# A change to a kernel

A Trainium2 kernel in raw Bass. Each change is traced through the code before it is run; then its result is given, and at the end why.

## The inputs

From the reference program:

~~~python
kernel_name = 'mk_gnn_ffn_d1_gnn_r8_d09e81'
~~~

The reference program's inputs, by name, type and shape:

~~~text
x: float32 [384, 1024]
src: int32 [6144]
dst: int32 [6144]
edge_type_5: int32 [6144]
L0_gnn_edge_type_weights: float32 [4]
L0_gnn_wq: float32 [1024, 1024]
L0_gnn_bq: float32 [1024]
L0_gnn_wk: float32 [1024, 1024]
L0_gnn_bk: float32 [1024]
L0_gnn_wv: float32 [1024, 1024]
L0_gnn_bv: float32 [1024]
L0_gnn_wiq: float32 [1024, 1024]
L0_gnn_biq: float32 [1024]
L0_gnn_wik: float32 [1024, 1024]
L0_gnn_bik: float32 [1024]
L0_gnn_wiv: float32 [1024, 1024]
L0_gnn_biv: float32 [1024]
L0_gnn_wo: float32 [1024, 1024]
L0_gnn_bo: float32 [1024]
L0_ffn_ln_g: float32 [1024]
L0_ffn_ln_b: float32 [1024]
L0_ffn_router_w: float32 [1024, 8]
L0_ffn_eg: float32 [8, 1024]
L0_ffn_eb: float32 [8, 1024]
L0_ffn_W1: float32 [8, 1024, 512]
L0_ffn_b1: float32 [8, 512]
L0_ffn_W2: float32 [8, 1024, 512]
L0_ffn_b2: float32 [8, 512]
L0_ffn_Wo: float32 [8, 512, 1024]
L0_ffn_bo: float32 [8, 1024]
~~~

## The kernel

This version passes the check below. Parts that the changes do not touch are left out, as marked.

~~~python
from contextlib import ExitStack, contextmanager
import numpy as np
import concourse.bass as bass
from concourse import mybir
from concourse.alu_op_type import AluOpType as ALU
F32 = mybir.dt.float32
F32R = mybir.dt.float32r
F16 = mybir.dt.float16
I32 = mybir.dt.int32
U32 = mybir.dt.uint32
ACT = mybir.ActivationFunctionType
AX = mybir.AxisListType.X
P = 128
N = 384
NT = N // P
D = 1024
KT = D // P
# ... lines 18 to 22 left out
NE = 8
# ... lines 24 to 26 left out
NEG = -1e30
BIG = 3.0e38
# ... lines 29 to 31 left out
GNN_CHUNKS = 7 * 4
# ... lines 33 to 36 left out
def expert_order():
    order = []
# ... lines 39 to 53 left out
FIRST = GNN_CHUNKS + 5
# ... lines 55 to 61 left out
def gnn_ffn(nc, x, src, dst, ety, srcb, dstb, ew, wg, bcols, bo, lng, lnb, lnbc_in, rw, egc, ebc, wf, b1, b2, be, out):
    ctx = ExitStack()
    with ctx:
        def sem(name):
            return ctx.enter_context(nc.semaphore(name))
        def psum(name, shape, dt=F32):
            return ctx.enter_context(nc.psum_tensor(name, shape, dt))
        def sb(stack, name, shape, dt):
            return stack.enter_context(nc.sbuf_tensor(name, shape, dt))
# ... lines 71 to 77 left out
        with gnn:
# ... lines 79 to 86 left out
            k_lo = sb(gnn, "k_lo", [P, KT, N], F32R)
# ... lines 88 to 101 left out
            q_hi = sb(gnn, "q_hi", [P, KT, N], F32R)
            q_lo = sb(gnn, "q_lo", [P, KT, N], F32R)
            pr = sb(gnn, "pr", [P, 3, 2, NT, N], F32)
        with ExitStack() as ffn:
# ... lines 106 to 113 left out
            xg_hi = sb(ffn, "xg_hi", [P, 2, KT, P], F32R)
            xg_lo = sb(ffn, "xg_lo", [P, 2, KT, P], F32R)
# ... lines 116 to 130 left out
            xf, u = xfb[:, 0:NT, :], xfb[:, NT, :]
            brow = sb(ffn, "brow", [P, 2 * D], F32R)
            with ExitStack() as router:
                xft = sb(router, "xft", [P, KT, P], F32)
            raws += [raw5[:, :], xfb[:, NT - 1:NT + 1, :].rearrange("p a d -> p (a d)")]
# ... lines 136 to 141 stand in the diff
            egb = sb(ffn, "egb", [P, 2, NE, KT], F32)
            selx = sb(ffn, "selx", [P, 3, P], F32R)
            r8 = sb(ffn, "r8", [P, 12, NT, NE], F32)
            r3 = sb(ffn, "r3", [P, 10, NT], F32)
            sels = sb(ffn, "sels", [P, NE], F32)
            sel16 = sb(ffn, "sel16", [P, NT, NE], F16)
            ones16 = sb(ffn, "ones16", [P, P], F16)
            later16 = sb(ffn, "later16", [P, P], F16)
            slots16 = sb(ffn, "slots16", [P, P], F16)
            tok16 = sb(ffn, "tok16", [P, NT], F16)
            slot_tok = sb(ffn, "slot_tok", [P, NE], U32)
            most = sb(ffn, "most", [P, 1], I32)
            over_cols = sb(ffn, "over_cols", [P, 2, KT], F32)
            lnbc, bw = over_cols[:, 0, :], over_cols[:, 1, :]
# ... lines 156 to 163 left out
        ps = psum("ps", [P, 8, CW])
        B = [ps[:, i, :] for i in range(8)]
        raw_ready = [sem(f"raw_ready{s}") for s in range(RAWS)]
        hi_done, lo_done, chunk_used = sem("hi_done"), sem("lo_done"), sem("chunk_used")
        x_in = [sem(f"x_in{t}") for t in range(NT)]
        edges_in, bias_in, keys_in = sem("edges_in"), sem("bias_in"), [sem("keys_in0"), sem("keys_in1")]
        consts_ready = sem("consts_ready")
        stats_ready, rstd_ready, pool_chain = sem("stats_ready"), sem("rstd_ready"), sem("pool_chain")
        normed, x_turned, x_hi, x_lo = sem("normed"), sem("x_turned"), sem("x_hi"), sem("x_lo")
        dve_chain, act_chain = sem("dve_chain"), sem("act_chain")
        bank_hi, group_evacuated = sem("bank_hi"), sem("group_evacuated")
        types_ready, base_filled, base_ready, base_stored = sem("types_ready"), sem("base_filled"), sem("base_ready"), sem("base_stored")
        places_ready, scattered, mask_in = sem("places_ready"), sem("scattered"), sem("mask_in")
        score_ready, score_max, exp_done = sem("score_ready"), sem("score_max"), sem("exp_done")
        inverse_ready, inverse_last = sem("inverse_ready"), sem("inverse_last")
        normalised, normalised_last = sem("normalised"), sem("normalised_last")
        v_act, v_dve = sem("v_act"), sem("v_dve")
        p_turned, at_act, at_dve = sem("p_turned"), sem("at_act"), sem("at_dve")
        attended, o_hi_done, o_lo_done = sem("attended"), sem("o_hi_done"), sem("o_lo_done")
        proj_ready, resid_in = sem("proj_ready"), sem("resid_in")
        stored = sem("stored")
        ffn_in, rows_in, ffn_consts, rows_ready = sem("ffn_in"), sem("rows_in"), sem("ffn_consts"), sem("rows_ready")
        resid_ready, var_ready, fr_ready, z_ready = sem("resid_ready"), sem("var_ready"), sem("fr_ready"), sem("z_ready")
        xf_turned, xft_ready, logits_ready, z_stored = sem("xf_turned"), sem("xft_ready"), sem("logits_ready"), sem("z_stored")
# ... lines 188 to 193 stand in the diff
            sem("x2_clipped"), sem("silu_done"), sem("h_ready"), sem("h_turned"), sem("ht_hi_done"), sem("ht_lo_done"))
        y_ready, y_stored = sem("y_ready"), [sem("y_stored0"), sem("y_stored1")]
        y_rows_in = [[sem(f"y_rows_in{j}_{t}") for t in range(NT)] for j in range(2)]
        last_oh, last_oh_turned, last_oh_ready = sem("last_oh"), sem("last_oh_turned"), sem("last_oh_ready")
        slot_gates, y_half, y_hi_done, y_lo_done = sem("slot_gates"), sem("y_half"), sem("y_hi_done"), sem("y_lo_done")
        rows_scaled, tile_added, last_summed, out_ready = sem("rows_scaled"), sem("tile_added"), sem("last_summed"), sem("out_ready")
        most_ready, over_raw, over_cols_in = sem("most_ready"), [sem(f"over_raw{s}") for s in range(3)], sem("over_cols_in")
        over_w_hi, over_w_lo, over_expert, over_z_in = sem("over_w_hi"), sem("over_w_lo"), sem("over_expert"), sem("over_z_in")
        over_sel, over_turned, over_hi, over_lo = sem("over_sel"), sem("over_turned"), sem("over_hi"), sem("over_lo")
        over_up, over_clipped, over_silu, over_h = sem("over_up"), sem("over_clipped"), sem("over_silu"), sem("over_h")
        over_scaled, over_h_turned, over_h_hi, over_h_lo, over_down, over_added = (
            sem("over_scaled"), sem("over_h_turned"), sem("over_h_hi"), sem("over_h_lo"), sem("over_down"), sem("over_added"))
        over_dve = sem("over_dve")
# ... lines 207 to 222 left out
        last_slots = hi[SLOT[UP_LAST]][:, D:D + 2 * NT * P].rearrange("p (e t s) -> p e t s", e=2, t=NT)
        y_hi = [hi[SLOT[c]][:, 0:D] for c in (UP_LAST, UP_LAST + 1)]
        y_lo = [lo[SLOT[c]][:, 0:D] for c in (UP_LAST, UP_LAST + 1)]
        slot_gate = r3[:, 7, 0:2]
# ... lines 227 to 232 stand in the diff
            if group >= 10:
                return [B[1], B[7], B[3]] if group == 10 else B[4:7]
            return [B[3], B[7], B[0], B[1]] if group % 2 == 0 else [B[2], B[4], B[5], B[6]]
        def wait_evacuated(engine, m):
# ... lines 237 to 249 left out
        def crowded(engine, at_end=None):
# ... lines 251 to 259 left out
        def _(sp):
            xv = x.rearrange("(t p) d -> p t d", p=P)
            for t in range(NT):
                sp.dma_start(xin[:, t, :], xv[:, t, :]).then_inc(x_in[t], 16)
            def load(c):
                if raw_before(c) is not None:
                    wait_lo(sp, raw_before(c))
                srcw = wg[c] if c < GNN_CHUNKS else wf[EXPERT_ORDER[c - GNN_CHUNKS][0], EXPERT_ORDER[c - GNN_CHUNKS][1]]
                sp.dma_start(raws[RAW[c]], srcw).then_inc(raw_ready[RAW[c]], 16)
            for c in range(GNN_CHUNKS):
                load(c)
                if c == 3:
                    sp.wait_ge(base_ready, 1)
                    sp.dma_start(mask_rows, mask8[:, :, :]).then_inc(base_stored, 16)
            sp.wait_ge(score_ready, NT * HEADS)
            for t in range(NT):
                sp.dma_start(xres[:, t, :], xv[:, t, :]).then_inc(resid_in, 16)
            for a, b in ((bob, bo), (lngb, lng), (lnbb, lnb)):
                sp.dma_start(a, b.partition_broadcast(P)).then_inc(resid_in, 16)
            load(GNN_CHUNKS)
            load(GNN_CHUNKS + 1)
            sp.wait_ge(rows_in, 1)
            for a, b in ((rws[:, :, :], rw), (lnbc, lnbc_in), (egb[:, 0, :, :], egc), (egb[:, 1, :, :], ebc)):
                sp.dma_start(a, b).then_inc(ffn_in, 16)
            for r in (0, 32):
                for a, cut in ((b1, slice(0, CW)), (b2, slice(CW, 2 * CW)), (be, slice(D, 2 * D))):
                    sp.dma_start(brow_f[r:r + NE, cut], a).then_inc(ffn_in, 16)
            for c in (GNN_CHUNKS + 2, GNN_CHUNKS + 4, GNN_CHUNKS + 5):
                load(c)
            sp.wait_ge(rows_ready, 1)
            load(GNN_CHUNKS + 3)
            for t in range(NT):
                sp.wait_ge(z_ready, t + 1)
                sp.dma_start(zbuf[t * P:(t + 1) * P, :], xf[:, t, :]).then_inc(z_stored, 16)
                if t == 1:
# ... lines 295 to 301 stand in the diff
            stores = 0
            for c in range(XF_FREE, CHUNKS):
                if stores < LAST[0] and c == min(f0(stores + 2) + 8, CHUNKS - 1):
# ... lines 305 to 311 stand in the diff
                sp.wait_ge(over_sel, e + 1)
                for j in range(EXP_CHUNKS):
                    if j >= 3:
                        sp.wait_ge(over_w_lo, e * EXP_CHUNKS + (j - 2))
                    sp.dma_start(raws[j % 3], wf[bass.ds(e, 1), j].rearrange("o p c -> (o p) c")).then_inc(over_raw[j % 3], 16)
                for j, a in enumerate((egc, ebc)):
                    sp.dma_start(over_cols[:, j, :], a[:, bass.ds(e, 1), :].rearrange("p o k -> p (o k)")).then_inc(over_cols_in, 16)
                for t in range(1, NT):
                    if t > 1:
                        sp.wait_ge(over_turned, e * (NT - 1) + (t - 1))
                    sp.dma_start(xg[:, 1, :], zbuf[t * P:(t + 1) * P, :]).then_inc(over_z_in, 16)
            for n in range(2 * NT):
                rows, cut = slice(n % NT * P, (n % NT + 1) * P), slice(n // NT * CW, (n // NT + 1) * CW)
                sp.wait_ge(out_ready, n + 1)
                sp.dma_start(out[rows, cut], xres[:, n % NT, cut]).then_inc(stored, 16)
            sp.wait_ge(stored, 16 * 2 * NT)
        @block.gpsimd
        def _(pool):
            chain = [0]
            def link(ins):
                chain[0] += 1
                ins.then_inc(pool_chain, 1)
                pool.wait_ge(pool_chain, chain[0])
# ... lines 335 to 343 left out
            link(pool.memset(mask8[:, :, :], NEG))
            for t in range(NT):
                pool.wait_ge(stats_ready, t + 1)
                link(pool.tensor_scalar(rs[:, t:t + 1], mv[:, t, 1:2], EPS, None, ALU.add))
                ins = pool.tensor_tensor(rs[:, 3 + t:4 + t], rs[:, t:t + 1], halfneg, ALU.pow)
                if t < 2:
                    link(ins)
                    link(pool.tensor_tensor(nmr[:, t:t + 1], mv[:, t, 0:1], rs[:, 3 + t:4 + t], ALU.mult))
                    ins = pool.tensor_scalar(nmr[:, t:t + 1], nmr[:, t:t + 1], -1.0, None, ALU.mult)
# ... lines 353 to 369 left out
            pool.memset(ones16[:, :], 1.0).then_inc(ffn_consts, 1)
            link(pool.memset(later16[:, :], 1.0))
            pool.affine_select(out=later16[:, :], in_=later16[:, :], compare_op=ALU.is_gt, fill=0.0, base=0,
                               pattern=[[1, P]], channel_multiplier=-1).then_inc(ffn_consts, 1)
            pool.iota(slots16[:, :], pattern=[[1, P]], base=0, channel_multiplier=0,
                      allow_small_or_imprecise_dtypes=True).then_inc(ffn_consts, 1)
            pool.iota(tok16[:, :], pattern=[[P, NT]], base=0, channel_multiplier=1,
                      allow_small_or_imprecise_dtypes=True).then_inc(ffn_consts, 1)
            pool.iota(r8[:, 10, :, :], pattern=[[0, NT], [-1, NE]], base=NE, channel_multiplier=0,
                      allow_small_or_imprecise_dtypes=True).then_inc(ffn_consts, 1)
            pool.iota(r8[:, 11, :, :], pattern=[[0, NT], [CAP, NE]], base=0, channel_multiplier=0,
                      allow_small_or_imprecise_dtypes=True).then_inc(ffn_consts, 1)
            def add_bias(t):
                pool.tensor_tensor(xres[:, t, :], xres[:, t, :], bob, ALU.add).then_inc(resid_ready, 1)
            for p in range(PAIRS):
                for a in range(2):
                    for i in range(2):
                        if a == 0:
                            pool.wait_ge(inverse_ready, 2 * p + i + 1)
                        pool.tensor_scalar(pr[:, p % 3, a, i, :], pr[:, p % 3, a, i, :], rinv[:, p % 3, i, a:a + 1], None,
                                           ALU.mult).then_inc(normalised, 1)
# ... lines 391 to 397 left out
            for t in range(NT):
# ... lines 399 to 402 left out
                pool.tensor_tensor(fr[:, t, 5:6], fr[:, t, 3:4], fr[:, t, 6:7], ALU.mult).then_inc(fr_ready, 1)
# ... lines 404 to 406 left out
                                        in_offset=bass.IndirectOffsetOnAxis(ap=rows_u[:, j, t:t + 1], axis=0)).then_inc(y_rows_in[j][t], 16)
            def gather_tokens(e, par):
                pool.indirect_dma_start(out=xg[:, par, :], out_offset=None, in_=zbuf[:, :],
# ... lines 410 to 423 stand in the diff
                    pool.wait_ge(xg_lo_done, 2 * e + 2)
                    gather_tokens(e + 2, e % 2)
                if e == NE - 1:
# ... lines 427 to 431 left out
                if e == NE - 1:
# ... lines 433 to 435 left out
                    for n in (4, 5):
                        t, j = GATHERS[n]
                        pool.wait_ge(rows_scaled, n - 3)
                        ins = pool.tensor_tensor(xres[:, t, :], xres[:, t, :], yg[:, YG_SLOT[n], :], ALU.add)
# ... lines 440 to 442 left out
                if 1 <= e < NE - 2:
                    pool.wait_ge(chunk_used, f0(e) + 5)
                    select(e + 2, (e + 2) % 3)
        @block.scalar
        def _(act):
# ... lines 448 to 462 left out
            def link(ins):
                chain[0] += 1
                ins.then_inc(act_chain, 1)
                act.wait_ge(act_chain, chain[0])
            for t in range(2):
                act.wait_ge(rstd_ready, t + 1)
                act.activation(xin[:, t, :], xin[:, t, :], ACT.Identity, scale=rs[:, 3 + t:4 + t], bias=nmr[:, t:t + 1]).then_inc(normed, 1)
# ... lines 470 to 493 left out
            for i in range(12):
# ... lines 495 to 503 left out
                if i == 0:
                    act.wait_ge(bias_in, 32)
                    link(act.activation(ewb[:, 1, :], ewb[:, 0, :], ACT.Abs))
                    link(act.activation(ewb[:, 1, :], ewb[:, 1, :], ACT.Exp, scale=-1.0))
# ... lines 508 to 539 left out
            for t in range(NT):
                if t:
                    act.wait_ge(logits_ready, t)
                for a in range(2):
                    act.wait_ge(xf_turned, 2 * t + a + 1)
                    act.activation(xft[:, 4 * a:4 * a + 4, :].rearrange("p k n -> p (k n)"), B[6 + a], ACT.Copy).then_inc(xft_ready, 1)
                if t:
                    split_hi((30, 32)[t - 1])
                act.wait_ge(fr_ready, 2 * t + 2)
# ... lines 549 to 557 stand in the diff
                        act.wait_ge(dve_scaled, 1)
                        act.sem_inc(xg_scaled, 1)
                        act.activation(xg_hi[:, par, 4:8, :].rearrange("p k n -> p (k n)"), xg[:, par, CW:D], ACT.Copy).then_inc(xg_hi_done, 1)
                        continue
                    act.wait_ge(xg_turned, 2 * e + a + 1)
                    for k in range(4 * a, 4 * a + 4):
                        ins = act.activation(xg[:, par, k * P:(k + 1) * P], B[5 + a][:, (k % 4) * P:(k % 4 + 1) * P],
                                             ACT.Identity, scale=egb[:, 0, e, k:k + 1], bias=egb[:, 1, e, k:k + 1])
                    ins.then_inc(xg_scaled, 1)
                    act.wait_ge(xg_scaled, 2 * e + a + 1)
                    act.activation(xg_hi[:, par, 4 * a:4 * a + 4, :].rearrange("p k n -> p (k n)"), xg[:, par, a * CW:(a + 1) * CW],
                                   ACT.Copy).then_inc(xg_hi_done, 1)
            def silu(e):
                act.wait_ge(x2_clipped, e + 1)
                act.activation(sg[:, :], x2c[:, :], ACT.Silu).then_inc(silu_done, 1)
            def turned_hi(e, par):
# ... lines 574 to 579 stand in the diff
                    turned_hi(e - 1, (e - 1) % 2)
                for k in nxt[0:3]:
                    if k:
                        split_hi(k)
# ... lines 584 to 596 left out
            act.activation(y_hi[0], y[:, 0, :], ACT.Copy, scale=slot_gate[:, 0:1]).then_inc(y_hi_done, 1)
            act.wait_ge(most_ready, 1)
            for n in (4, 5):
                t, j = GATHERS[n]
                act.wait_ge(y_rows_in[j][t], 16)
                act.activation(yg[:, YG_SLOT[n], :], yg[:, YG_SLOT[n], :], ACT.Copy, scale=r3[:, 8 + j, t:t + 1]).then_inc(rows_scaled, 1)
            for half in range(2):
                act.wait_ge(y_half, half + 1)
                act.wait_ge(chunk_used, UP_LAST + 2)
                act.activation(y_hi[1][:, half * CW:(half + 1) * CW], y[:, 1, half * CW:(half + 1) * CW], ACT.Copy,
                               scale=slot_gate[:, 1:2]).then_inc(y_hi_done, 1)
            with crowded(act) as e:
# ... lines 609 to 613 left out
                for t in range(1, NT):
                    step = e * (NT - 1) + t
                    act.wait_ge(over_turned, step)
                    for k in range(KT):
                        ins = act.activation(xg[:, 0, k * P:(k + 1) * P], B[5 + k // 4][:, (k % 4) * P:(k % 4 + 1) * P],
                                             ACT.Identity, scale=over_cols[:, 0, k:k + 1], bias=over_cols[:, 1, k:k + 1])
# ... lines 620 to 627 left out
        def _(dve):
            chain = [0]
            def link(ins):
                chain[0] += 1
                ins.then_inc(dve_chain, 1)
                dve.wait_ge(dve_chain, chain[0])
            def split_lo(c):
                dve.wait_ge(hi_done, c + 1)
                dve.tensor_tensor(lo[SLOT[c]][:, :], raws[RAW[c]], f32(hi[SLOT[c]][:, :]), ALU.subtract).then_inc(lo_done, 1)
# ... lines 637 to 641 left out
            def x_norm(t):
                dve.wait_ge(rstd_ready, t + 1)
                dve.wait_ge(normed, t)
                dve.tensor_scalar(xin[:, t, :], xin[:, t, :], mv[:, t, 0:1], rs[:, 3 + t:4 + t], ALU.subtract, ALU.mult).then_inc(normed, 1)
# ... lines 646 to 698 left out
            def duplicates(q):
# ... lines 700 to 714 left out
                dve.tensor_tensor(bits[:, 1, part], colf[:, 2, part], colf[:, 3, part], ALU.add).then_inc(places_ready, 1)
            def maxima(p, i, heads=(0, 1)):
                if p >= 3 and i == 0:
                    dve.wait_ge(p_turned, 6 * (p - 2))
                for a in heads:
                    n = NT * p + i
                    dve.wait_ge(score_ready, 2 * n + a + 1)
                    dve.tensor_tensor_reduce(out=pr[:, p % 3, a, i, :], in0=SCORES[n % 2][a][:, 0:N], in1=mask8[:, i, :],
                                             scale=-SCALE8, scalar=BIG, op0=ALU.add, op1=ALU.min,
# ... lines 724 to 728 left out
            def normalise_last(p):
                dve.wait_ge(inverse_last, p + 1)
                for a in range(2):
                    dve.tensor_scalar(pr[:, p % 3, a, NT - 1, :], pr[:, p % 3, a, NT - 1, :], rinv[:, p % 3, NT - 1, a:a + 1], None,
                                      ALU.mult).then_inc(normalised_last, 1)
# ... lines 734 to 762 left out
            for p in range(PAIRS + 1):
                if p == 0:
                    inverse(1, 1)
                elif p + 1 < PAIRS:
# ... lines 767 to 781 left out
                if p >= 1:
                    dve.wait_ge(o_hi_done, p)
                    dve.scalar_tensor_tensor(out=t_lo[:, p - 1, :], in0=SUMMED[:, 0:N], scalar=gbias[:, 5, p - 1:p], in1=f32(t_hi[:, p - 1, :]),
                                             op0=ALU.add, op1=ALU.subtract).then_inc(o_lo_done, 1)
                if p == PAIRS - 1:
                    split_lo(OUT_LAST - 2)
            split_lo(OUT_LAST - 1)
            split_lo(OUT_LAST)
            split_lo(GNN_CHUNKS)
# ... lines 791 to 795 left out
            def centre(t, h):
                cut = slice(h * CW, (h + 1) * CW)
                dve.scalar_tensor_tensor(out=u[:, cut], in0=xres[:, t, cut], scalar=fmv[:, t, 0:1], in1=lngb[:, cut],
                                         op0=ALU.subtract, op1=ALU.mult).then_inc(u_ready, 1)
# ... lines 800 to 809 stand in the diff
                v, a, b = fmv[:, t, 1:2], fr[:, t, 2:3], fr[:, t, 0:1]
                link(dve.bn_aggr(fmv[:, t, 0:2], xstat[:, t, :, :].rearrange("p a b -> p (a b)")))
                if t:
                    dve.wait_ge(xf_turned, 2 * t)
                centre(t, 0)
# ... lines 815 to 825 stand in the diff
                                              op0=ALU.mult, op1=ALU.add))
                both_stats(xf[:, t, :], xstat[:, t, :, :], fmv[:, t, 2:4])
                link(dve.tensor_scalar(fr[:, t, 3:4], fmv[:, t, 2:3], -1.0, None, ALU.mult))
                dve.tensor_scalar(fr[:, t, 1:2], fmv[:, t, 3:4], EPS, None, ALU.add).then_inc(var_ready, 1)
                if t == 0:
                    dve.wait_ge(ffn_in, 16 * 10)
                    link(dve.tensor_copy(brow[:, :], brow_f[:, :]))
# ... lines 833 to 872 stand in the diff
                    link(dve.tensor_tensor(tmp[early], oh[early], pos[early], ALU.mult))
                    link(dve.tensor_reduce(r3[:, 5, :], tmp[early], AX, ALU.add))
                    link(dve.tensor_tensor(tmp[early], oh[early], first_row[early], ALU.mult))
                    link(dve.tensor_reduce(r3[:, 6, :], tmp[early], AX, ALU.add))
                    link(dve.scalar_tensor_tensor(out=r3[:, 3 + j, :], in0=r3[:, 5, :], scalar=float(CAP - 1),
                                                  in1=r3[:, 6, :], op0=ALU.min, op1=ALU.add))
                dve.tensor_copy(rows_u[:, :, :], r3[:, 3:5, :]).then_inc(rows_u_ready, 1)
            def gate_columns():
                dve.wait_ge(gates_ready, 1)
                link(dve.tensor_tensor(over_gate, oh1, wide(r3[:, 8, :]), ALU.mult))
                link(dve.tensor_tensor(tmp, oh2, wide(r3[:, 9, :]), ALU.mult))
                link(dve.tensor_tensor(tmp, tmp, over_gate, ALU.add))
                link(dve.scalar_tensor_tensor(out=over_gate, in0=pos, scalar=float(CAP), in1=tmp, op0=ALU.is_ge, op1=ALU.mult))
                link(dve.scalar_tensor_tensor(out=gates, in0=pos, scalar=float(CAP), in1=tmp, op0=ALU.is_lt, op1=ALU.mult))
                for j, oh in enumerate((oh1, oh2)):
                    link(dve.tensor_tensor(tmp[early], oh[early], gates[early], ALU.mult))
                    link(dve.tensor_reduce(r3[:, 8 + j, :], tmp[early], AX, ALU.add))
                dve.tensor_copy(most[:, :], r3[:, 2, 0:1]).then_inc(most_ready, 1)
            def tokens_lo(e, par):
                for a in range(2):
                    half = slice(4 * a, 4 * a + 4)
                    dve.wait_ge(xg_hi_done, 2 * e + a + 1)
                    dve.tensor_tensor(xg_lo[:, par, half, :].rearrange("p k n -> p (k n)"), xg[:, par, a * CW:(a + 1) * CW],
                                      f32(xg_hi[:, par, half, :]).rearrange("p k n -> p (k n)"), ALU.subtract).then_inc(xg_lo_done, 1)
            def hidden_lo(e, par):
                dve.wait_ge(ht_hi_done, e + 1)
                dve.tensor_tensor(ht_lo[:, par, :, :].rearrange("p k n -> p (k n)"), B[2],
                                  f32(ht_hi[:, par, :, :]).rearrange("p k n -> p (k n)"), ALU.subtract).then_inc(ht_lo_done, 1)
            def store_y(e, par):
                dve.wait_ge(chunk_used, f0(e + 1) + 6 if e < NE - 1 else CHUNKS)
                if e >= 2:
                    dve.wait_ge(y_stored[par], 16 * (e // 2))
                dve.tensor_scalar(y[:, par, :].rearrange("p (a n) -> p a n", a=2), ps[:, 3:5, :], 10000.0, -10000.0,
                                  ALU.min, ALU.max).then_inc(y_ready, 1)
            dve.wait_ge(xg_turned, 2)
            for k in range(4, 8):
                ins = dve.tensor_scalar(xg[:, 0, k * P:(k + 1) * P], B[6][:, (k % 4) * P:(k % 4 + 1) * P],
# ... lines 910 to 915 stand in the diff
                nxt = [k if FIRST <= k < CHUNKS else None for k in range(f0(e) + 3, f0(e) + 9)]
                if e:
                    hidden_lo(e - 1, (e - 1) % 2)
                if e >= 2:
                    store_y(e - 2, e % 2)
                if nxt[0]:
                    split_lo(nxt[0])
                if e == NE - 1:
                    wait_lo(dve, UP_LAST)
                    for j in range(2):
                        for t in range(NT):
                            ins = dve.tensor_scalar(last_rows[:, j, t, :], slots16[:, :], posm[:, t, LAST[j]:LAST[j] + 1], None, ALU.is_equal)
                    ins.then_inc(last_oh, 1)
                if nxt[1]:
                    split_lo(nxt[1])
# ... lines 931 to 938 left out
                if nxt[2]:
                    split_lo(nxt[2])
# ... lines 941 to 946 left out
                link(dve.tensor_tensor(hh[:, :], B[0], sg[:, :], ALU.mult))
                dve.tensor_scalar(hh[:, :], hh[:, :], 10000.0, -10000.0, ALU.min, ALU.max).then_inc(h_ready, 1)
                for k in nxt[3:6]:
                    if k:
                        split_lo(k)
            def add_rows(n):
                t, j = GATHERS[n]
                dve.wait_ge(y_rows_in[j][t], 16)
                link(dve.scalar_tensor_tensor(out=xres[:, t, :], in0=yg[:, YG_SLOT[n], :], scalar=r3[:, 8 + j, t:t + 1],
                                              in1=xres[:, t, :], op0=ALU.mult, op1=ALU.add))
            def y_rest(e, cut):
                dve.scalar_tensor_tensor(out=y_lo[e][:, cut], in0=y[:, e, cut], scalar=slot_gate[:, e:e + 1], in1=f32(y_hi[e][:, cut]),
                                         op0=ALU.mult, op1=ALU.subtract).then_inc(y_lo_done, 1)
# ... lines 960 to 975 left out
            for half in range(2):
                for t in range(NT):
# ... lines 978 to 980 left out
                    dve.tensor_tensor(xres[:, t, halves[half]], xres[:, t, halves[half]], B[SUM_BANKS[t][half]],
                                      ALU.add).then_inc(out_ready, 1)
            dve.wait_ge(out_ready, 2 * NT)
            with crowded(dve) as e:
                dve.tensor_copy(fr[:, :, 7:8], over_gate[:, :, bass.ds(e, 1)])
                dve.tensor_copy(selx[:, 0, :], sels[:, bass.ds(e, 1)].to_broadcast([P, P])).then_inc(over_sel, 1)
# ... lines 987 to 990 left out
                for t in range(1, NT):
# ... lines 992 to 998 left out
                    dve.tensor_tensor(hh[:, :], B[0], sg[:, :], ALU.mult).then_inc(over_dve, 1)
# ... lines 1000 to 1008 left out
                    dve.scalar_tensor_tensor(out=xres[:, t, :], in0=y[:, 0, :], scalar=fr[:, t, 7:8],
                                             in1=xres[:, t, :], op0=ALU.mult, op1=ALU.add).then_inc(over_added, 1)
                    dve.wait_ge(over_added, step)
        @block.tensor
        def _(pe):
# ... lines 1014 to 1017 left out
            def keep_busy(times, bank=B[1]):
                for _ in range(times):
                    pe.matmul(bank[:, 0:P], ident[:, :], ident[:, :], start=True, stop=True)
# ... lines 1021 to 1097 left out
            def first_half():
                for n, (s, m) in enumerate(((0, 0), (0, 1), (1, 0))):
# ... lines 1100 to 1106 left out
                    for b in range(4):
                        if n == 0 and b >= 2:
                            pe.wait_ge(x_lo, b - 1)
                        for k in range(CK):
                            ins = pe.matmul(banks(0)[b][:, 0:N], weight(0, k, slice(b * P, (b + 1) * P))[s], (xt_hi, xt_lo)[m][:, k, :],
                                            start=n == 0 and k == 0, stop=False)
                ins.then_inc(chunk_used, 1)
            keep_busy(4, B[3])
            first_half()
            half(0, range(CK, KT))
# ... lines 1117 to 1142 left out
            def router_turn(t, ks):
                for k in ks:
                    if k % 4 == 0:
                        pe.wait_ge(u_ready, 2 * t + k // 4 + 1)
                        if t:
                            pe.wait_ge(xft_ready, 2 * (t - 1) + k // 4 + 1)
                    ins = pe.transpose(B[6 + k // 4][:, (k % 4) * P:(k % 4 + 1) * P], u[:, k * P:(k + 1) * P], ident[:, :])
                    if k % 4 == 3:
                        ins.then_inc(xf_turned, 1)
                    if t == NT - 1 and k == 0:
                        ins.then_inc(chunk_used, 1)
            def router_logits(t, ks):
                for k in ks:
                    if t == 0 and k == 0:
                        pe.wait_ge(ffn_in, 16 * 10)
                    if k % 4 == 0:
                        pe.wait_ge(xft_ready, 2 * t + k // 4 + 1)
# ... lines 1160 to 1165 stand in the diff
                    for k in range(KT):
                        if t == 0:
# ... lines 1168 to 1208 stand in the diff
                        ins.then_inc(xg_turned, 1)
            def up(bank, e, par, c, cols):
                pe.matmul(bank, selx[:, e % 3, :], brow[:, cols], start=True, stop=False)
                for part in range(2):
                    wait_lo(pe, c + part)
                    pe.wait_ge(xg_lo_done, 2 * e + part + 1)
                    for kk in range(CK):
                        k = CK * part + kk
                        ins = three(bank, (xg_hi[:, par, k, :], xg_lo[:, par, k, :]), weight(c + part, kk), False, k == KT - 1)
                    ins.then_inc(chunk_used, 1)
            def down(e, par, c):
# ... lines 1220 to 1222 left out
                for part in range(2):
                    cols = slice(D + part * CW, D + (part + 1) * CW)
                    pe.matmul(B[3 + part], selx[:, e % 3, :], brow[:, cols], start=True, stop=False)
                for part in range(2):
                    wait_lo(pe, c + part)
                    for k in range(HT):
                        ins = three(B[3 + part], (ht_hi[:, par, k, :], ht_lo[:, par, k, :]), weight(c + part, k), False, k == HT - 1)
                    ins.then_inc(chunk_used, 1)
            def turn_hidden(e):
                pe.wait_ge(h_ready, e + 1)
                if e:
                    pe.wait_ge(ht_lo_done, e)
# ... lines 1235 to 1241 stand in the diff
                c = up_chunks(e)
                pe.wait_ge(sel_set, e + 1)
# ... lines 1244 to 1249 stand in the diff
                    pe.wait_ge(h_ready, e)
                up(B[0], e, par, c + 2, slice(0, CW))
                if e:
                    down(e - 1, 1 - par, c + 4)
                turn_hidden(e)
            pe.wait_ge(last_oh, 1)
            pe.wait_ge(xg_scaled, 2 * NE)
# ... lines 1257 to 1259 left out
            for j in range(2):
                for t in range(NT):
                    ins = pe.matmul(B[7][:, j:j + 1], last_rows[:, j, t, :], gates[:, t, LAST[j]:LAST[j] + 1], start=t == 0, stop=t == NT - 1)
# ... lines 1263 to 1279 left out
            def over_sum(bank, act_hi, act_lo, tiles, chunk0, bias_cols):
                pe.matmul(bank, selx[:, 0, :], brow[:, bias_cols], start=True, stop=False)
                for k in range(tiles):
                    s, w = chunk0 + k // CK, slice(k % CK * CW, (k % CK + 1) * CW)
                    ins = three(bank, (act_hi[:, 0, k, :], act_lo[:, 0, k, :]), (hi[s][:, w], lo[s][:, w]), False, k == tiles - 1)
# ... lines 1285 to 1287 left out
            with crowded(pe) as e:
                pe.wait_ge(over_sel, e + 1)
                pe.wait_ge(over_w_lo, e * EXP_CHUNKS + EXP_CHUNKS)
                for t in range(1, NT):
# ... lines 1292 to 1295 left out
                    for k in range(KT):
# ... lines 1297 to 1300 left out
                    over_sum(B[0], xg_hi, xg_lo, KT, 2, slice(0, CW)).then_inc(over_up, 1)
# ... lines 1302 to 1307 left out
                    over_sum(B[4], ht_hi, ht_lo, HT, 5, slice(D + CW, 2 * D)).then_inc(over_down, 1)
# ... lines 1309 to 1343 left out
~~~

## The check

Each version is built for the chip and then run in the instruction-level simulator with its race detector on. The run must end, and the outputs must be finite and agree with the reference within bounds. A version can fail by a data race, a semaphore race, a deadlock, NaN or inf, wrong values, a read of memory that it has not written, or a refusal by the build. The simulator fills memory that was never written with NaN and refuses most reads of bytes that still belong to an earlier tile.

## Change 1, to the kernel above

~~~diff
--- before.py
+++ after.py
@@ -136,6 +136,7 @@
             hh = sb(ffn, "hh", [P, CW], F32)
             with ExitStack() as router2:
                 slot_oh = sb(router2, "slot_oh", [P, NE, NT, P], F16)
+                first_oh = sb(router2, "first_oh", [P, NT, P], F32)
             ht_hi = sb(ffn, "ht_hi", [P, 2, HT, P], F32R)
             ht_lo = sb(ffn, "ht_lo", [P, 2, HT, P], F32R)
             rws = sb(ffn, "rws", [P, KT, NE], F32)
@@ -188,6 +189,7 @@
         gap_ready, gates_ready, sel_ready, pos_ready = sem("gap_ready"), sem("gates_ready"), sem("sel_ready"), sem("pos_ready")
         slot_oh_ready, tok_summed, tok_ready, rows_u_ready = sem("slot_oh_ready"), sem("tok_summed"), sem("tok_ready"), sem("rows_u_ready")
         u_ready, bw_ready, dve_scaled = sem("u_ready"), sem("bw_ready"), sem("dve_scaled")
+        first_oh_ready = sem("first_oh_ready")
         gathered, sel_set = [sem("gathered0"), sem("gathered1")], sem("sel_set")
         xg_turned, xg_scaled, xg_hi_done, xg_lo_done = sem("xg_turned"), sem("xg_scaled"), sem("xg_hi_done"), sem("xg_lo_done")
         x2_clipped, silu_done, h_ready, h_turned, ht_hi_done, ht_lo_done = (
@@ -227,6 +229,7 @@
         lg, eq, ranked, oh1, gates, oh2, pos, tmp, posm, over_gate = (r8[:, j, :, :] for j in range(10))
         SUM_BANKS = [(0, 1), (5, 6), (2, 7)]
         LOGITS = [B[0][:, 0:NE], B[0][:, NE:2 * NE], B[3][:, 4 * NE:5 * NE]]
+        BIASED = B[1][:, 2 * P:2 * P + NE]
         TOK_BANK = [B[2], B[4]] + [B[7]] * (NE - 2)
         SCORES, TURNED, SUMMED = [(B[0], B[2]), (B[1], B[7])], B[4:7], B[3]
         def banks(group):
@@ -295,7 +298,7 @@
                     load(GNN_CHUNKS + 6)
                     sp.wait_ge(var_ready, 2 * NT)
                     load(LNB_FREE)
-            sp.wait_ge(gathered[0], 16)
+            sp.wait_ge(gathered[1], 16)
             def y_store(e, par):
                 sp.wait_ge(y_ready, e + 1)
                 sp.dma_start(ybuf[e * CAP:(e + 1) * CAP, :], y[:, par, :]).then_inc(y_stored[par], 16)
@@ -305,7 +308,7 @@
                     y_store(stores, stores % 2)
                     stores += 1
                 if c == XF_FREE:
-                    sp.wait_ge(sel_set, 1)
+                    sp.wait_ge(xg_turned, 2)
                 load(c)
             with crowded(sp, at_end=(over_added, NE * (NT - 1))) as e:
                 sp.wait_ge(over_expert, e + 1)
@@ -410,14 +413,12 @@
                                         in_offset=bass.IndirectOffsetOnAxis(ap=slot_tok[:, e:e + 1], axis=0)).then_inc(gathered[par], 16)
             def select(e, slot):
                 pool.tensor_copy(selx[:, slot, :], sels[:, e:e + 1].to_broadcast([P, P])).then_inc(sel_set, 1)
+            select(0, 0)
             pool.wait_ge(z_stored, 16 * NT)
             pool.wait_ge(tok_ready, 1)
-            gather_tokens(0, 0)
+            gather_tokens(1, 1)
+            select(1, 1)
             pool.wait_ge(tok_ready, 2)
-            gather_tokens(1, 1)
-            select(0, 0)
-            select(1, 1)
-            pool.wait_ge(tok_ready, 3)
             select(2, 2)
             for e in range(NE):
                 if e < NE - 2:
@@ -549,9 +550,6 @@
                 act.activation(xf[:, t, :], xf[:, t, :], ACT.Identity, scale=fr[:, t, 6:7], bias=fr[:, t, 5:6]).then_inc(z_ready, 1)
                 for c in ((29,), (31,), ())[t]:
                     split_hi(c)
-            act.wait_ge(gap_ready, 1)
-            act.activation(r3[:, 8, :], r3[:, 7, :], ACT.Sigmoid)
-            act.activation(r3[:, 9, :], r3[:, 7, :], ACT.Sigmoid, scale=-1.0).then_inc(gates_ready, 1)
             def scale_tokens(e, par):
                 for a in range(2):
                     if e == 0 and a == 1:
@@ -574,6 +572,9 @@
                 act.wait_ge(h_turned, e + 1)
                 act.activation(ht_hi[:, par, :, :].rearrange("p k n -> p (k n)"), B[2], ACT.Copy).then_inc(ht_hi_done, 1)
             scale_tokens(0, 0)
+            act.wait_ge(gap_ready, 1)
+            act.activation(r3[:, 8, :], r3[:, 7, :], ACT.Sigmoid)
+            act.activation(r3[:, 9, :], r3[:, 7, :], ACT.Sigmoid, scale=-1.0).then_inc(gates_ready, 1)
             for e in range(NE):
                 nxt = [k if FIRST <= k < CHUNKS else None for k in range(f0(e) + 3, f0(e) + 9)]
                 if e:
@@ -800,10 +801,50 @@
             def scale_logits(t):
                 link(dve.scalar_tensor_tensor(out=lg[:, t, :], in0=LOGITS[t], scalar=fr[:, t, 4:5], in1=bw,
                                               op0=ALU.mult, op1=ALU.add))
+            order, first_row = r8[:, 10, :, :], r8[:, 11, :, :]
+            m1, m2, mx = r3[:, 0, :], r3[:, 1, :], r3[:, 2, :]
+            def wide(v, tiles=NT):
+                return v.unsqueeze(2).to_broadcast([P, tiles, NE])
+            def largest_of_two(values, top, onehot):
+                two = slice(0, 2)
+                link(dve.tensor_reduce(top[:, two], values[:, two, :], AX, ALU.max))
+                link(dve.tensor_tensor(eq[:, two, :], values[:, two, :], wide(top[:, two], 2), ALU.is_equal))
+                link(dve.tensor_tensor(ranked[:, two, :], eq[:, two, :], order[:, two, :], ALU.mult))
+                link(dve.tensor_reduce(mx[:, two], ranked[:, two, :], AX, ALU.max))
+                link(dve.tensor_tensor(onehot[:, two, :], ranked[:, two, :], wide(mx[:, two], 2), ALU.is_equal))
+            def largest_of_last(values, top, onehot):
+                link(dve.tensor_reduce(top[:, 2:3], values[:, 2, :], AX, ALU.max))
+                link(dve.scalar_tensor_tensor(out=ranked[:, 2, :], in0=values[:, 2, :], scalar=top[:, 2:3], in1=order[:, 2, :],
+                                              op0=ALU.is_equal, op1=ALU.mult))
+                link(dve.tensor_reduce(mx[:, 2:3], ranked[:, 2, :], AX, ALU.max))
+                link(dve.tensor_scalar(onehot[:, 2, :], ranked[:, 2, :], mx[:, 2:3], None, ALU.is_equal))
+            def select_experts(tiles, largest):
+                largest(lg, m1, oh1)
+                link(dve.scalar_tensor_tensor(out=gates[:, tiles, :], in0=oh1[:, tiles, :], scalar=NEG, in1=lg[:, tiles, :],
+                                              op0=ALU.mult, op1=ALU.add))
+                largest(gates, m2, oh2)
+                dve.tensor_tensor(sel16[:, tiles, :], oh1[:, tiles, :], oh2[:, tiles, :], ALU.add).then_inc(sel_ready, 1)
+            def places(tiles, n):
+                dve.wait_ge(sel_ready, n)
+                link(dve.tensor_scalar(tmp[:, tiles, :], sel16[:, tiles, :], -1024.0, 1024.0, ALU.mult, ALU.add))
+                dve.wait_ge(pos_ready, n)
+                link(dve.tensor_tensor(posm[:, tiles, :], B[2][:, tiles.start * NE:tiles.stop * NE].rearrange("p (t e) -> p t e", e=NE),
+                                       tmp[:, tiles, :], ALU.add))
+                for t in range(tiles.start, tiles.stop):
+                    ins = dve.tensor_scalar(first_oh[:, t, :], slots16[:, :], posm[:, t, 0:1], None, ALU.is_equal)
+                ins.then_inc(first_oh_ready, 1)
             for t in range(NT):
                 dve.wait_ge(resid_ready, t + 1)
                 for h in range(2):
                     cut = slice(h * CW, (h + 1) * CW)
+                    if t == NT - 1 and h == 1:
+                        dve.wait_ge(ffn_consts, 6)
+                        dve.wait_ge(bw_ready, 1)
+                        link(dve.tensor_copy(bw, BIASED))
+                        dve.wait_ge(logits_ready, NT - 1)
+                        for r in range(NT - 1):
+                            scale_logits(r)
+                        select_experts(slice(0, 2), largest_of_two)
                     dve.wait_ge(proj_ready, 2 * t + h + 1)
                     link(dve.tensor_tensor(xres[:, t, cut], xres[:, t, cut], B[2 * t + h], ALU.add))
                     link(dve.bn_stats(xstat[:, t, h, :], xres[:, t, cut]))
@@ -815,11 +856,6 @@
                 link(dve.tensor_scalar(a, v, EPS, EPS, ALU.add, ALU.mult))
                 dve.tensor_tensor(b, a, v, ALU.add).then_inc(var_ready, 1)
                 centre(t, 1)
-                if t == NT - 1:
-                    dve.wait_ge(bw_ready, 1)
-                    link(dve.tensor_copy(bw, B[2][:, NE:2 * NE]))
-                    for r in range(NT - 1):
-                        scale_logits(r)
                 dve.wait_ge(u_ready, 2 * t + 2)
                 dve.wait_ge(fr_ready, 2 * t + 1)
                 link(dve.scalar_tensor_tensor(out=xf[:, t, :], in0=u[:, :], scalar=fr[:, t, 4:5], in1=lnbb[:, :],
@@ -833,40 +869,21 @@
                     dve.tensor_tensor(brow[32:48, :], brow_f[32:48, :], f32(brow[32:48, :]), ALU.subtract).then_inc(rows_ready, 1)
                 elif t == 1:
                     split_lo(GNN_CHUNKS + 1)
-            order, first_row = r8[:, 10, :, :], r8[:, 11, :, :]
-            m1, m2, mx = r3[:, 0, :], r3[:, 1, :], r3[:, 2, :]
-            def wide(v):
-                return v.unsqueeze(2).to_broadcast([P, NT, NE])
-            def largest(values, top, onehot):
-                link(dve.tensor_reduce(top, values, AX, ALU.max))
-                link(dve.tensor_tensor(eq, values, wide(top), ALU.is_equal))
-                link(dve.tensor_tensor(ranked, eq, order, ALU.mult))
-                link(dve.tensor_reduce(mx, ranked, AX, ALU.max))
-                link(dve.tensor_tensor(onehot, ranked, wide(mx), ALU.is_equal))
-            dve.wait_ge(ffn_consts, 6)
+            places(slice(0, 2), 1)
             dve.wait_ge(logits_ready, NT)
             scale_logits(NT - 1)
-            largest(lg, m1, oh1)
-            link(dve.scalar_tensor_tensor(out=gates, in0=oh1, scalar=NEG, in1=lg, op0=ALU.mult, op1=ALU.add))
-            largest(gates, m2, oh2)
-            dve.tensor_tensor(sel16[:, :, :], oh1, oh2, ALU.add).then_inc(sel_ready, 1)
+            select_experts(slice(2, 3), largest_of_last)
+            places(slice(2, 3), 2)
             dve.tensor_tensor(r3[:, 7, :], m1, m2, ALU.subtract).then_inc(gap_ready, 1)
-            dve.wait_ge(sel_ready, 1)
-            link(dve.tensor_scalar(tmp, sel16[:, :, :], -1024.0, 1024.0, ALU.mult, ALU.add))
-            dve.wait_ge(pos_ready, 1)
-            link(dve.tensor_copy(pos, B[3][:, 0:NT * NE].rearrange("p (t e) -> p t e", t=NT)))
-            link(dve.tensor_tensor(posm, pos, tmp, ALU.add))
-            for e in range(NE):
+            def slot_columns(e):
                 for t in range(NT):
                     ins = dve.tensor_scalar(slot_oh[:, e, t, :], slots16[:, :], posm[:, t, e:e + 1], None, ALU.is_equal)
                 ins.then_inc(slot_oh_ready, 1)
-                if e < 2:
-                    dve.wait_ge(tok_summed, e + 1)
-                    dve.tensor_copy(slot_tok[:, e:e + 1], TOK_BANK[e][:, e:e + 1]).then_inc(tok_ready, 1)
-            dve.tensor_reduce(r3[:, 2, 0:1], B[3][:, NT * NE:(NT + 1) * NE], AX, ALU.max)
-            dve.wait_ge(tok_summed, NE)
-            dve.tensor_copy(slot_tok[:, 2:NE], B[7][:, 2:NE]).then_inc(tok_ready, 1)
-            split_lo(FIRST - 3)
+            slot_columns(1)
+            dve.wait_ge(tok_summed, 1)
+            dve.tensor_copy(slot_tok[:, 1:2], TOK_BANK[1][:, 1:2]).then_inc(tok_ready, 1)
+            link(dve.tensor_copy(pos, B[2][:, 0:NT * NE].rearrange("p (t e) -> p t e", t=NT)))
+            dve.tensor_reduce(r3[:, 2, 0:1], B[2][:, NT * NE:(NT + 1) * NE], AX, ALU.max)
             early = (slice(None), slice(None), slice(0, LAST[0]))
             def row_columns():
                 for j, oh in enumerate((oh1, oh2)):
@@ -910,6 +927,11 @@
                                         egb[:, 0, 0, k:k + 1], egb[:, 1, 0, k:k + 1], ALU.mult, ALU.add)
             ins.then_inc(dve_scaled, 1)
             tokens_lo(0, 0)
+            for e in range(2, NE):
+                slot_columns(e)
+            split_lo(FIRST - 3)
+            dve.wait_ge(tok_summed, NE - 1)
+            dve.tensor_copy(slot_tok[:, 2:NE], B[7][:, 2:NE]).then_inc(tok_ready, 1)
             split_lo(FIRST - 2)
             split_lo(FIRST - 1)
             for e in range(NE):
@@ -1160,6 +1182,21 @@
                     ins = pe.matmul(LOGITS[t], xft[:, k, :], rws[:, k, :], start=k == 0, stop=k == KT - 1)
                 if k == KT - 1:
                     ins.then_inc(logits_ready, 1)
+            def bias_logits(ks):
+                for k in ks:
+                    ins = pe.matmul(BIASED, lnbc[:, k:k + 1].to_broadcast([P, P]), rws[:, k, :], start=k == 0, stop=k == KT - 1)
+                if k == KT - 1:
+                    ins.then_inc(bw_ready, 1)
+            def positions(t):
+                for j in range(t + 1):
+                    ins = pe.matmul(B[2][:, t * NE:(t + 1) * NE], ones16[:, :] if j < t else later16[:, :], sel16[:, j, :],
+                                    start=j == 0, stop=j == t)
+                return ins
+            def first_tokens(k, tiles):
+                for t in tiles:
+                    ins = pe.matmul(B[5 + k // 4][:, (k % 4) * P:(k % 4 + 1) * P], xf[:, t, k * P:(k + 1) * P], first_oh[:, t, :],
+                                    start=k % 4 == 0 and t == 0, stop=t == NT - 1, skip_group_check=True)
+                return ins
             for t in range(NT):
                 tok = slice(t * P, (t + 1) * P)
                 for h in range(2):
@@ -1168,41 +1205,50 @@
                             wait_lo(pe, 24 + 2 * h + k // CK)
                             if h == 0:
                                 pe.wait_ge(o_lo_done, k + 1)
-                        elif h == 0 and k >= 5:
-                            router_turn(t - 1, (2 * k - 10, 2 * k - 9))
-                        elif h == 1 and k == 0:
-                            router_turn(t - 1, (6, 7))
-                        elif h == 1 and 3 <= k < 7:
-                            router_logits(t - 1, (2 * k - 6, 2 * k - 5))
+                        elif h == 0 and k >= 4:
+                            router_turn(t - 1, (2 * k - 8, 2 * k - 7))
+                        elif h == 1 and 1 <= k < 5:
+                            router_logits(t - 1, (2 * k - 2, 2 * k - 1))
+                            if t == 1:
+                                bias_logits((2 * k - 2, 2 * k - 1))
                         ins = three(B[2 * t + h], (t_hi[:, k, tok], t_lo[:, k, tok]), weight(24 + 2 * h + k // CK, k % CK),
                                     k == 0, k == KT - 1)
                         if t == NT - 1 and (h, k) in ((0, CK), (1, 0), (1, CK - 1)):
                             ins.then_inc(chunk_used, 1)
                     ins.then_inc(proj_ready, 1)
-            for k in range(KT):
-                ins = pe.matmul(B[2][:, NE:2 * NE], lnbc[:, k:k + 1].to_broadcast([P, P]), rws[:, k, :], start=k == 0, stop=k == KT - 1)
-            ins.then_inc(bw_ready, 1)
+            pe.wait_ge(sel_ready, 1)
+            pe.wait_ge(ffn_consts, 6)
+            positions(0)
+            positions(1).then_inc(pos_ready, 1)
+            keep_busy(7)
             router_turn(NT - 1, range(KT))
             router_logits(NT - 1, range(KT))
-            keep_busy(6)
-            pe.wait_ge(sel_ready, 1)
-            pe.wait_ge(ffn_consts, 6)
-            for t in range(NT):
-                for j in range(t + 1):
-                    ins = pe.matmul(B[3][:, t * NE:(t + 1) * NE], ones16[:, :] if j < t else later16[:, :], sel16[:, j, :],
-                                    start=j == 0, stop=j == t)
+            pe.wait_ge(first_oh_ready, 1)
+            pe.wait_ge(z_ready, 2)
+            for k in range(6):
+                first_tokens(k, (0, 1))
+            pe.wait_ge(sel_ready, 2)
             for j in range(NT):
-                ins = pe.matmul(B[3][:, NT * NE:(NT + 1) * NE], ones16[:, :], sel16[:, j, :], start=j == 0, stop=j == NT - 1)
-            ins.then_inc(pos_ready, 1)
-            for e in range(NE):
-                pe.wait_ge(slot_oh_ready, e + 1)
+                pe.matmul(B[2][:, NT * NE:(NT + 1) * NE], ones16[:, :], sel16[:, j, :], start=j == 0, stop=j == NT - 1)
+            positions(2).then_inc(pos_ready, 1)
+            for k in range(6, KT):
+                first_tokens(k, (0, 1))
+            pe.wait_ge(first_oh_ready, 2)
+            pe.wait_ge(z_ready, NT)
+            for k in range(KT):
+                ins = first_tokens(k, (2,))
+                if k % 4 == 3:
+                    ins.then_inc(xg_turned, 1)
+            def token_sum(e):
                 for t in range(NT):
                     ins = pe.matmul(TOK_BANK[e][:, e:e + 1], slot_oh[:, e, t, :], tok16[:, t:t + 1], start=t == 0, stop=t == NT - 1)
                 ins.then_inc(tok_summed, 1)
+            pe.wait_ge(slot_oh_ready, 1)
+            token_sum(1)
+            keep_busy(8)
             def turn_tokens(e, par):
-                pe.wait_ge(gathered[par], 16 * (e // 2 + 1))
-                if e:
-                    pe.wait_ge(xg_scaled, 2 * e)
+                pe.wait_ge(gathered[par], 16 * ((e + 1) // 2))
+                pe.wait_ge(xg_scaled, 2 * e)
                 for k in range(KT):
                     ins = pe.transpose(B[5 + k // 4][:, (k % 4) * P:(k % 4 + 1) * P], xg[:, par, k * P:(k + 1) * P], ident[:, :])
                     if k % 4 == 3:
@@ -1235,7 +1281,6 @@
                 for k in range(HT):
                     ins = pe.transpose(B[2][:, k * P:(k + 1) * P], hh[:, k * P:(k + 1) * P], ident[:, :])
                 ins.then_inc(h_turned, 1)
-            turn_tokens(0, 0)
             pe.wait_ge(rows_ready, 1)
             for e in range(NE):
                 par = e % 2
@@ -1244,6 +1289,10 @@
                 if e:
                     pe.wait_ge(x2_clipped, e)
                 up(B[1], e, par, c, slice(CW, 2 * CW))
+                if e == 0:
+                    for later_e in range(2, NE):
+                        pe.wait_ge(slot_oh_ready, later_e)
+                        token_sum(later_e)
                 if e + 1 < NE:
                     turn_tokens(e + 1, 1 - par)
                 if e:
~~~

### Trace

1. Hunks in order:
   - `first_oh` [P,NT,P] F32 joins `slot_oh` in `router2`.
   - Semaphore `first_oh_ready` is new.
   - `BIASED` is B[1] columns 256:264.
   - SP waits on `gathered[1]`, then `xg_turned` 2 for XF_FREE.
   - Pool: `select(0, 0)` moves early, the gather of expert 0 goes, and `tok_ready` has two steps.
   - ACT sigmoids move behind `scale_tokens(0, 0)`.
   - DVE selects experts for tiles 0-1 inside t=2, h=1, and tile 2 later. `places` fills `posm` and `first_oh`. `slot_columns` is split, and `pos` comes from B[2].
   - PE: `bias_logits`, `positions`, `first_tokens` into B[5]/B[6], `token_sum`, shifted router steps, and new `gathered` counts.

2. Space and overlay. `slot_oh` takes 8*3*128*2 = 6144 bytes and `first_oh` 1536, ending at 7680. Assuming HT is 4 (`hh` is 512 wide and `turn_hidden` cuts it by P), `ht_hi` and `ht_lo` take 4096 each, so 8192 covers both and `rws` stays clear. Does `first_oh` overlay `xft`, which the last router turn still needs? `xft` is 4096 bytes. `hh` (2048) starts where it did, so `first_oh` begins 8192 bytes in, beyond it. `slot_oh[1]` sits at 2816..3584, inside `xft`, but `slot_columns(1)` follows `dve.wait_ge(logits_ready, NT)`. The ACT write of `ht_hi` needs `h_turned` 1, behind every `token_sum` on PE, and the Trainium skill's tensor engine page says matmuls complete in program order. No overlap is live.

3. Bias logits. `router_logits(0, ...)` at t=1, h=1, k=1 waits `ffn_in` 160 and `xft_ready` 1 before `bias_logits((0, 1))`. That `xft_ready` follows `centre(0, 0)`, hence both proj reads of B[0] and B[1]. The k values 1..4 give columns 0,1 to 6,7, and k=7 increments `bw_ready`. Could `keep_busy(7)`, which writes B[1], meet the DVE read `link(dve.tensor_copy(bw, BIASED))`? It sits behind `sel_ready` 1, which DVE raises after that link.

4. Router interleave. h=0, k=4..7 gives turns (0,1)..(6,7), and h=1, k=1..4 gives logits 0..7. Can DVE at t=2, h=1 block on `logits_ready` 2 for ever? Logits of tile 1 need turns of tile 1, then `u_ready` 4, which DVE gave in iteration 1. The ACT copy of tile 1 waits only `logits_ready` 1. PE then waits `sel_ready` 1, which DVE raises before waiting for `proj_ready` 6. No cycle.

5. Selection for tiles 0-1. `fr[:, r, 4:5]` is covered by `fr_ready` 3, awaited at t=1. `order` and `slots16` come under `ffn_consts` 6, and the six printed increments match. Each dependent op is linked. For tile 2, `ranked` is equality times order, `mx` is at least 1, and the one-hot is the single largest, as before. `m1`, `m2` and `mx` slices are disjoint by tile.

6. B[2]. Proj of tile 1 used it and DVE evacuated it in iteration 1. `positions(0)` and `positions(1)` fill columns 0:16, and DVE reads them after `pos_ready` 1. PE writes columns 24:32 and 16:24 after `sel_ready` 2, which DVE raises after the linked read of 0:16. Does the new `start` destroy 0:16? The Trainium skill's PSUM page says the first-matmul flag clears bits, not data. The later `pos` copy and max read a stable bank, since PE's next B[2] write is `turn_hidden(0)` behind `h_ready` 1.

7. `first_tokens` in B[5]/B[6]. k=0, t=0 starts B[5]; k=1..3, t=0 find clear bits and overwrite; t=1 adds. k=4 starts B[6], k=5 follows, and k=6,7 come after the B[2] matmuls. Then t=2 adds to all eight with no further start, so no partial sum is lost. B[5] was evacuated before `first_oh_ready` 1, and ACT's reads of B[6] are covered by `xft_ready` 5 and 6 in `router_logits(2)`. `xf` is covered by `z_ready` 2, then 3. The output is [feature, slot], the layout the old transpose gave. An empty slot is now zero instead of token 0, and both are finite. Rows past the count are not addressed by the printed `row_columns` sums.

8. Does the XF_FREE load overwrite `xf[:, 2, :]` while PE reads it? `xg_turned` 2 arrives on the last matmul, k=7, t=2. `gathered[1]` 16 follows Pool's `z_stored` 48, so the stores have also read it. The load closes on both.

9. Token sums. `slot_oh_ready` is 1 for expert 1, then 2..7; PE waits `later_e` = 2..7. `tok_summed` totals 7 = NE - 1. Can DVE's wait for 7 stall `up(B[1], 0)`? That call needs chunk splits 28 and 29, `xg_lo_done` 2, `rows_ready` and `sel_set` 1. The splits and `tokens_lo(0, 0)` precede the wait, assuming `up_chunks(0)` begins at 28, whose defining line is left out. `select(0, 0)` precedes Pool's waits. B[7] columns each start their own group, completed in turn. B[4] column 1 is read before `down(0)` can write.

10. Gathers. Expert 1 brings `gathered[1]` to 16, expert 2 `gathered[0]` to 16, expert 3 `gathered[1]` to 32. `16 * ((e + 1) // 2)` gives 16, 16, 32, and 64 for e=7, the fourth gather there. `xg[:, 0]` is refilled after `xg_lo_done` 2. `slot_tok[:, 0]` has no printed reader left.

11. Pool and ACT order. The `sels` writer is left out. Pool's `fr` loop presumably waits on tile 2's `var_ready`, which DVE raises after `ffn_consts` 6, so the earlier select has an ordering path. ACT: `scale_tokens` waits `dve_scaled`, whose DVE producer does not need `gates_ready`. `gap_ready` was raised earlier, and `gate_columns` comes later. Chunk 30's split now follows `xg_turned`, whose chain needs ACT's `z_ready`, not SP's store, so SP loads cannot close a ring.

12. Weighing. No fault was found. The riskiest new access is PE's read of `xf[:, 2, :]` against the XF_FREE load, closed by `sp.wait_ge(xg_turned, 2)`. Next is accumulation across interleaved groups in B[5]/B[6], closed by one start per bank. What remains is unprinted aliasing or a builder check. The forecast is a pass.

Verdict before the run: it passes the check (chance of passing: 84 in 100).

### Result

The version passed the check. It also gave the right result on a Trainium2 chip.

## Why change 1 passed

A near version failed with a data race:

~~~text
PsumBankConflict: PSUM bank conflict (core 0): DVE READ(ps) and the earlier PE WRITE(ps) both use PSUM bank 0, partitions 0-31, and nothing orders them: the earlier instruction is PE instruction #1668 and engine DVE is only synchronized with PE instructions through #1648.
Prior Instruction I-4603 :  PE Matmult out=[dt.float32@ps_set+8:[[4096, 128], [1, 8]]] in=[dt.float32@rws_set+56:[[64, 128], [1, 8]], dt.float32@xft_set+896:[[1024, 128], [1, 128]]] start_tensor_calc=False stop_tensor_calc=True tile_size=(128, 128) tile_position=(0, 0)  update:S[logits_ready]++1
[cut]
~~~

From that version to this one (the hunks that bear on the fault; one other is left out):

~~~diff
--- before.py
+++ after.py
@@ -829,5 +829,5 @@
                 link(dve.tensor_scalar(tmp[:, tiles, :], sel16[:, tiles, :], -1024.0, 1024.0, ALU.mult, ALU.add))
                 dve.wait_ge(pos_ready, n)
-                link(dve.tensor_tensor(posm[:, tiles, :], B[3][:, tiles.start * NE:tiles.stop * NE].rearrange("p (t e) -> p t e", e=NE),
+                link(dve.tensor_tensor(posm[:, tiles, :], B[2][:, tiles.start * NE:tiles.stop * NE].rearrange("p (t e) -> p t e", e=NE),
                                        tmp[:, tiles, :], ALU.add))
                 for t in range(tiles.start, tiles.stop):
@@ -842,6 +842,6 @@
                         dve.wait_ge(bw_ready, 1)
                         link(dve.tensor_copy(bw, BIASED))
+                        dve.wait_ge(logits_ready, NT - 1)
                         for r in range(NT - 1):
-                            dve.wait_ge(logits_ready, r + 1)
                             scale_logits(r)
                         select_experts(slice(0, 2), largest_of_two)
@@ -1191,5 +1190,5 @@
             def positions(t):
                 for j in range(t + 1):
-                    ins = pe.matmul(B[3][:, t * NE:(t + 1) * NE], ones16[:, :] if j < t else later16[:, :], sel16[:, j, :],
+                    ins = pe.matmul(B[2][:, t * NE:(t + 1) * NE], ones16[:, :] if j < t else later16[:, :], sel16[:, j, :],
                                     start=j == 0, stop=j == t)
                 return ins
@@ -1230,10 +1229,9 @@
                 first_tokens(k, (0, 1))
             pe.wait_ge(sel_ready, 2)
+            for j in range(NT):
+                pe.matmul(B[2][:, NT * NE:(NT + 1) * NE], ones16[:, :], sel16[:, j, :], start=j == 0, stop=j == NT - 1)
             positions(2).then_inc(pos_ready, 1)
             for k in range(6, KT):
                 first_tokens(k, (0, 1))
-            for j in range(NT):
-                ins = pe.matmul(B[3][:, NT * NE:(NT + 1) * NE], ones16[:, :], sel16[:, j, :], start=j == 0, stop=j == NT - 1)
-            ins.then_inc(pos_ready, 1)
             pe.wait_ge(first_oh_ready, 2)
             pe.wait_ge(z_ready, NT)
~~~

The place most easily broken is bank 0. `LOGITS[0]` and `LOGITS[1]` are columns 0:8 and 8:16 of `B[0]`, and DVE now reads them during t=2, h=1, just when PE issues `router_logits(1, ...)`.

The near version waited `logits_ready` `r + 1` inside the loop. With r=0, DVE could read columns 0:8 while PE was still writing 8:16. The message names that write: `ps_set+8`, `xft_set+896` (k=7) and `logits_ready++1`. The DVE side is likely `scale_logits(0)`, since it is not printed.

Here `dve.wait_ge(logits_ready, NT - 1)` stands before both reads, so tile 1's last write is complete. PE's next logits, tile 2, go to `B[3]`. The rule is in the message and in the Trainium skill's PSUM page: two engines must be ordered by bank and quadrant, not by address.

The same diff clears likely siblings, not run separately. `positions` and its DVE read leave `B[3]`, where `LOGITS[2]` could be written during the read of columns 0:16. The count matmuls now precede `positions(2).then_inc(pos_ready, 1)`, so they are complete before DVE's read of columns 16:24 in the same bank.

The trace in hindsight. The forecast was right. Step 6 carried most weight: it ordered the `B[2]` writes and reads by bank, and step 3 did so for `BIASED`. No step examined DVE reading `B[0]` columns 0:8 against PE writing 8:16; step 4 used the `logits_ready` 2 wait only for a deadlock question, and step 12 ranked another access riskiest.

Step 4 is false in "The ACT copy of tile 1 waits only `logits_ready` 1": it also waits `xf_turned` 3 and 4.

Step 2 assumed HT is 4, step 9 assumed `up_chunks(0)` begins at 28, and step 11 guessed Pool's `var_ready` wait. The pass settles the doubt in step 12 about a builder check.

To carry over. When a consumer's read is moved earlier, into the producer's still-running sequence, list every result that shares the PSUM bank and check that the wait covers the last write to that bank that does not itself wait for the read, not only the columns being read.
